# A change to a kernel

A Trainium2 kernel in Tile. Each change is traced through the code before it is run; then its result is given, and at the end why.

## The inputs

From the reference program:

~~~python
kernel_name = 'mk_prb_d2_jaxref_r8_d4d57d'
~~~

The reference program's inputs, by name, type and shape:

~~~text
L0_attn_X: float32 [8, 256, 128]
L0_attn_ln_g: float32 [128]
L0_attn_ln_b: float32 [128]
L0_attn_W_up1: float32 [256, 128]
L0_attn_conv_w: float32 [256, 1, 4]
L0_attn_conv_b: float32 [256]
L0_attn_W_ll: float32 [288, 256]
L0_attn_b_ll: float32 [288]
L0_attn_A_log: float32 [256, 16]
L0_attn_W_up2: float32 [256, 128]
L0_attn_W_down: float32 [128, 256]
L0_attn_b_down: float32 [128]
L0_ffn_Wr: float32 [128, 8]
L0_ffn_W1: float32 [8, 128, 512]
L0_ffn_b1: float32 [8, 512]
L0_ffn_W2: float32 [8, 512, 128]
L0_ffn_b2: float32 [8, 128]
L1_attn_Wq: float32 [8, 16, 16]
L1_attn_Wk: float32 [8, 16, 16]
L1_attn_Wv: float32 [8, 16, 16]
L1_attn_W1: float32 [128, 128]
L1_attn_W2: float32 [128, 128]
L1_attn_gn_w: float32 [128]
L1_attn_gn_b: float32 [128]
L1_ffn_Wr: float32 [128, 16]
L1_ffn_br: float32 [16]
L1_ffn_W1: float32 [16, 128, 512]
L1_ffn_b1: float32 [16, 512]
L1_ffn_W2: float32 [16, 512, 128]
L1_ffn_b2: float32 [16, 128]
~~~

## The kernel

This version passes the check below. Parts that the changes do not touch are left out, as marked.

~~~python
from contextlib import ExitStack
import concourse.bass as bass
import concourse.tile as tile
from concourse import mybir
from concourse.masks import make_identity
from concourse._compat import with_exitstack
F32 = mybir.dt.float32
I32 = mybir.dt.int32
BF16 = mybir.dt.bfloat16
AF = mybir.ActivationFunctionType
ALU = mybir.AluOpType
AX = mybir.AxisListType
PSUM = bass.MemoryType.PSUM
P = 128
NB = 8
L = 256
NT = NB * L
NC = NT // P
DM = 128
D = 256
ND = D // P
N = 16
K = 4
E0 = 8
CAP = 512
NS = CAP // P
DI = 512
NH = DI // P
E1 = 16
HEADS = 8
HD = DM // HEADS
EPS = 1e-5
BLK = 512
NBLK = NT // BLK
HALF = NT // 2
T1 = 2 * NT // P + E1 - 1
ROW1 = DM + 2
WB = DI + NH * DM + NH
@with_exitstack
def block_kernel(ctx: ExitStack, tc: tile.TileContext, a: dict, out: bass.AP):
    nc = tc.nc
    def bc(ap, axis, n):
        shape = list(ap.shape)
        shape.insert(axis, n)
        return ap.unsqueeze(axis).to_broadcast(shape)
    const = ctx.enter_context(tc.tile_pool(name="const", bufs=1))
    dram = ctx.enter_context(tc.tile_pool(name="dram", bufs=1, space=bass.MemoryType.DRAM))
    xn_d = dram.tile([NT, DM + E0], F32, name="xn_d")
    acc_d = dram.tile([NT, DM], F32, name="acc_d")
    xs_d = dram.tile([T1 * P, ROW1], F32, name="xs_d")
    y_d = dram.tile([2 * NT + T1 * P, DM], F32, name="y_d")
    ident = const.tile([P, P], F32, name="ident")
    make_identity(nc, ident)
    ones = const.tile([P, P], F32, name="ones")
    nc.gpsimd.memset(ones, 1.0)
    triu = const.tile([P, P], F32, name="triu")
# ... lines 57 to 59 left out
    )
    ones_b = const.tile([P, P], BF16, name="ones_b")
    nc.vector.tensor_copy(ones_b, ones)
    triu_b = const.tile([P, P], BF16, name="triu_b")
    nc.vector.tensor_copy(triu_b, triu)
    eps_t = const.tile([P, 1], F32, name="eps_t")
    nc.gpsimd.memset(eps_t, EPS)
    iota_i = const.tile([P, P], I32, name="iota_i")
    nc.gpsimd.iota(iota_i, pattern=[[1, P]], base=0, channel_multiplier=0)
    iota_f = const.tile([P, P], F32, name="iota_f")
    nc.vector.tensor_copy(iota_f, iota_i)
    tok_i = const.tile([P, 2, NC], I32, name="tok_i")
    nc.gpsimd.iota(tok_i[:, 0, :], pattern=[[P, NC]], base=0, channel_multiplier=0)
    nc.gpsimd.iota(tok_i[:, 1, :], pattern=[[0, NC]], base=0, channel_multiplier=1)
    tok_f = const.tile([P, 2, NC], F32, name="tok_f")
    nc.vector.tensor_copy(tok_f, tok_i)
    runs = const.tile([P, E0, NC], F32, name="runs")
    nc.gpsimd.memset(runs, 1.0)
    nc.gpsimd.memset(runs[:, :, 0:1], 0.0)
    runs1 = const.tile([P, E1, NC], F32, name="runs1")
    nc.gpsimd.memset(runs1, 1.0)
    nc.gpsimd.memset(runs1[:, :, 0:1], 0.0)
    zrow = const.tile([P, DM + 1], F32, name="zrow")
    nc.gpsimd.memset(zrow, 0.0)
    free_i = const.tile([P, T1], I32, name="free_i")
# ... lines 85 to 87 left out
    with nc.allow_non_contiguous_dma(reason="one word of each row"):
        unused.append(nc.scalar.dma_start(xs_v[:, :, DM + 1 :], free_i.bitcast(F32).unsqueeze(2)))
    rev_i = const.tile([P, E1], I32, name="rev_i")
    nc.gpsimd.iota(rev_i, pattern=[[-1, E1]], base=E1, channel_multiplier=0)
    rev_f = const.tile([P, E1], F32, name="rev_f")
    nc.vector.tensor_copy(rev_f, rev_i)
    def load(name, shape, src=None, pool=const):
        t = pool.tile(shape, F32, name=name + "_sb")
        nc.sync.dma_start(t, a[name] if src is None else src)
        return t
    mid = ctx.enter_context(tc.tile_pool(name="mid", bufs=1))
    gate = mid.tile([P, ND, NT], F32, name="gate")
    def after_all(i, *groups):
        for g in groups:
            for j in g:
                tc.add_manual_dep(
                    i.ins, j.ins.name,
                    mybir.DependencyInfo(mybir.DependencyClass.Sync, mybir.DependencyReason.DATA),
                    reason="rows by index",
                )
    def ln_stats(pool, src, tag):
        st = pool.tile([P, NC, 6], F32, name=f"st_{tag}")
        mv = pool.tile([P, NC, 2], F32, name=f"mv_{tag}")
        for c in range(NC):
            nc.vector.bn_stats(st[:, c, :], src[:, c, :])
            nc.vector.bn_aggr(mv[:, c, :], st[:, c, :])
        sd = pool.tile([P, NC], F32, name=f"sd_{tag}")
        nc.scalar.activation(sd, mv[:, :, 1], AF.Sqrt, bias=eps_t)
        rs = pool.tile([P, NC], F32, name=f"rs_{tag}")
        nc.vector.reciprocal(rs, sd)
        return mv, rs
    def ln_apply(dst, src, mv, rs):
        for c in range(NC):
            nc.vector.tensor_scalar(
                dst[:, c, :], src[:, c, :], mv[:, c, 0:1], rs[:, c : c + 1],
                ALU.subtract, ALU.mult,
            )
    with ExitStack() as l0:
        main = l0.enter_context(tc.tile_pool(name="main", bufs=1))
        ps_y = l0.enter_context(tc.tile_pool(name="ps_y", bufs=1, space=PSUM))
        ps_b = l0.enter_context(tc.tile_pool(name="ps_b", bufs=2, space=PSUM))
        ps_m = l0.enter_context(tc.tile_pool(name="ps_m", bufs=2, space=PSUM))
        xm = main.tile([P, ND, NT], F32, name="xm")
        delta = main.tile([P, ND, NT], F32, name="delta")
        BC = main.tile([2 * N, NT], F32, name="BC")
        sc = main.tile([P, E0, NC], F32, name="sc")
        sel = l0.enter_context(tc.tile_pool(name="sel", bufs=1))
        with ExitStack() as pre:
            prep = pre.enter_context(tc.tile_pool(name="prep", bufs=1))
            x = prep.tile([P, NC, DM], F32, name="x", tag="big", bufs=8)
# ... lines 138 to 147 left out
            wll = load("wll", [P, ND, D + 2 * N], a["wll"].rearrange("(c p) e -> p c e", p=P))
            bll_d = load("bll_d", [P, ND])
            bll_bc = load("bll_bc", [2 * N, 1])
            alog = load("alog", [P, ND, N], a["alog"].rearrange("(c p) n -> p c n", p=P))
            wdown = load("wdown", [P, ND, DM], a["wdown"].rearrange("(c p) e -> p c e", p=P))
            bdown = load("bdown", [P, DM], a["bdown"].partition_broadcast(P))
            b1_0 = load("b1_0", [P, E0, NH])
            xn = prep.tile([P, NC, DM], F32, name="xn", tag="big", bufs=8)
# ... lines 156 to 159 left out
            xh = prep.tile([P, NC, DM], F32, name="xh", tag="big", bufs=8)
            mv, rs = ln_stats(prep, xn, "i")
            ln_apply(xh, xn, mv, rs)
            nc.gpsimd.tensor_add(x, x, xn)
            nc.gpsimd.tensor_add(x, x, bc(bdown, 1, NC))
            nc.sync.dma_start(acc_d.rearrange("(c p) d -> p c d", p=P), x)
            xnT = prep.tile([P, NT], F32, name="xnT", tag="big", bufs=8)
            XnT = prep.tile([P, NT], F32, name="XnT")
            for q in range(4):
                pt = ps_m.tile([P, BLK], F32, name=f"pt_xn{q}", tag="m")
# ... lines 170 to 172 left out
            for q in range(4):
                pt = ps_b.tile([P, BLK], F32, name=f"pt_xh{q}", tag="b")
# ... lines 175 to 179 left out
            pl = ps_m.tile([P, NC, E0], F32, name="pl", tag="m")
# ... lines 181 to 184 left out
            mx = prep.tile([P, NC], F32, name="mx")
            nc.vector.tensor_reduce(mx, pl, AX.X, ALU.max)
            ex = prep.tile([P, NC, E0], F32, name="ex")
            nc.vector.tensor_tensor(ex, pl, bc(mx, 2, E0), ALU.subtract)
            nc.scalar.activation(ex, ex, AF.Exp)
            sm = prep.tile([P, NC], F32, name="sm")
# ... lines 191 to 195 left out
            thr = sel.tile([P, E0], I32, name="thr")
            nc.vector.memset(thr, 0)
            for bit in range(28, -1, -2):
                cand = sel.tile([P, 3, E0], I32, name=f"cand{bit}", tag="cand", bufs=2)
# ... lines 200 to 203 left out
                ge = sel.tile([P, 3, E0, NC], F32, name=f"ge{bit}", tag="ge", bufs=2)
# ... lines 205 to 208 left out
                cp = sel.tile([P, 3, E0], F32, name=f"cp{bit}", tag="cp", bufs=2)
                nc.vector.tensor_reduce(cp, ge, AX.X, ALU.add)
                pc = ps_m.tile([P, 3, E0], F32, name=f"pc{bit}", tag="m")
# ... lines 212 to 215 left out
                keep = sel.tile([P, 3, E0], I32, name=f"keep{bit}", tag="keep", bufs=2)
# ... lines 217 to 220 left out
            def before(v, tag):
                inc = sel.tile([P, E0, NC], F32, name=f"inc_{tag}")
                nc.vector.tensor_tensor_scan(
                    inc.rearrange("p e c -> p (e c)"), runs.rearrange("p e c -> p (e c)"),
                    v.rearrange("p e c -> p (e c)"), 0.0, ALU.mult, ALU.add,
                )
                nc.vector.tensor_sub(inc, inc, v)
                pp = ps_m.tile([P, E0, NC], F32, name=f"pp_{tag}", tag="m")
                ppf = pp.rearrange("p e c -> p (e c)")
                nc.tensor.matmul(ppf, triu, v.rearrange("p e c -> p (e c)"), start=True, stop=False)
                nc.tensor.matmul(ppf, ones, inc.rearrange("p e c -> p (e c)"), start=False, stop=True)
                return pp
            gt = sel.tile([P, E0, NC], F32, name="gt")
            nc.vector.tensor_tensor(gt, sc, thr_b, ALU.is_gt)
            eq = sel.tile([P, E0, NC], F32, name="eq")
            nc.vector.tensor_tensor(eq, sc, thr_b, ALU.is_equal)
            cgt = sel.tile([P, E0], F32, name="cgt")
            nc.vector.tensor_reduce(cgt, gt, AX.X, ALU.add)
            pc = ps_m.tile([P, E0], F32, name="pcg", tag="m")
            nc.tensor.matmul(pc, ones, cgt, start=True, stop=True)
            room = sel.tile([P, E0], F32, name="room")
            nc.vector.tensor_scalar(room, pc, -1.0, float(CAP), ALU.mult, ALU.add)
            pe = before(eq, "eq")
            fit = sel.tile([P, E0, NC], F32, name="fit")
# ... lines 245 to 248 left out
            slot = sel.tile([P, E0, NC], F32, name="slot")
            nc.vector.tensor_scalar(slot, gt, -4096.0, 4096.0, ALU.mult, ALU.add)
            nc.vector.tensor_add(slot, slot, pp)
            slot_i = sel.tile([P, E0, NC], I32, name="slot_i")
            nc.vector.tensor_copy(slot_i, slot)
            half_i = sel.tile([P, E0, NC], I32, name="half_i")
            nc.vector.tensor_scalar(half_i, slot_i, 7, None, ALU.logical_shift_right)
            nc.vector.tensor_scalar(slot_i, slot_i, P - 1, None, ALU.bitwise_and)
            jh = sel.tile([P, E0, NC], F32, name="jh")
            nc.vector.tensor_copy(jh, half_i)
            jl = sel.tile([P, E0, NC], F32, name="jl")
            nc.vector.tensor_copy(jl, slot_i)
            XgT = sel.tile([P, E0, CAP], F32, name="XgT")
            idx = sel.tile([P, E0, NS], I32, name="idx")
            gs = sel.tile([P, E0, NS], F32, name="gs")
            for e in range(E0):
                ol = sel.tile([P, NC, P], BF16, name=f"ol{e}", tag="ol", bufs=2)
# ... lines 266 to 268 left out
                oh = sel.tile([P, NC, NS], F32, name=f"oh{e}", tag="oh", bufs=2)
# ... lines 270 to 272 left out
                rr = sel.tile([P, NC, 2, NS], BF16, name=f"rr{e}", tag="rr", bufs=2)
                for k in range(2):
                    nc.vector.tensor_mul(rr[:, :, k, :], oh, bc(tok_f[:, k, :], 2, NS))
                pi = ps_m.tile([P, 2, NS], F32, name=f"pi{e}", tag="m")
# ... lines 277 to 282 left out
                tk = sel.tile([P, NS], F32, name=f"tk{e}", tag="tk", bufs=2)
                nc.vector.tensor_copy(tk, pi[:, 0, :])
                nc.vector.tensor_add(idx[:, e, :], tk, pi[:, 1, :])
                pt = ps_m.tile([P, CAP], F32, name=f"pxg{e}", tag="m")
                for s in range(NS):
                    xg = sel.tile([P, DM + E0], F32, name=f"xg{e}_{s}", tag="xg", bufs=4)
# ... lines 289 to 295 left out
            for dc in range(ND):
                xpad = prep.tile([P, NB, L + K - 1], F32, name=f"xpad{dc}", tag="big", bufs=8)
                nc.gpsimd.memset(xpad[:, :, 0 : K - 1], 0.0)
                for q in range(NBLK):
                    pu = ps_b.tile([P, BLK], F32, name=f"pu{dc}_{q}", tag="b")
# ... lines 301 to 320 left out
                for q in range(NBLK):
                    pg = ps_b.tile([P, BLK], F32, name=f"pg{dc}_{q}", tag="b")
# ... lines 323 to 326 left out
                    last_silu = nc.scalar.activation(
                        gate[:, dc, q * BLK : (q + 1) * BLK], pg, AF.Silu
                    )
            for q in range(NBLK):
                pb = ps_b.tile([2 * N, BLK], F32, name=f"pbc{q}", tag="b")
                for kc in range(ND):
                    nc.tensor.matmul(
                        pb, wll[:, kc, D : D + 2 * N], xm[:, kc, q * BLK : (q + 1) * BLK],
                        start=(kc == 0), stop=(kc == ND - 1),
                    )
                nc.vector.tensor_scalar(
                    BC[:, q * BLK : (q + 1) * BLK], pb, bll_bc, None, ALU.add
                )
            An = main.tile([P, ND, N], F32, name="An")
            rA = main.tile([P, ND, N], F32, name="rA")
            with tc.issue_after(last_silu.ins):
                nc.scalar.activation(An, alog, AF.Exp)
                nc.vector.tensor_scalar(An, An, -1.0, None, ALU.mult)
                nc.vector.reciprocal(rA, An)
                ww, zz = [], []
                for dc in range(ND):
                    dl = delta[:, dc, :]
                    for q in range(NBLK):
                        pd = ps_b.tile([P, BLK], F32, name=f"pd{dc}_{q}", tag="b")
# ... lines 351 to 360 left out
                    z = prep.tile([P, NT], F32, name=f"z{dc}", tag="big", bufs=8)
                    nc.scalar.activation(z, dl, AF.Abs)
                    nc.scalar.activation(z, z, AF.Exp, scale=-1.0)
                    w = prep.tile([P, NT], F32, name=f"w{dc}", tag="big", bufs=8)
# ... lines 365 to 373 left out
        ffn = l0.enter_context(tc.tile_pool(name="ffn", bufs=2))
        ssm = l0.enter_context(tc.tile_pool(name="ssm", bufs=2))
        w1v = a["w1_0"]
        w2v = a["w2_0"]
        def expert_hidden(e):
            w1 = ffn.tile([P, DI], F32, name=f"w1_{e}", tag="w1")
            nc.sync.dma_start(w1, w1v[e])
            ht = ffn.tile([P, NH, CAP], F32, name=f"ht{e}", tag="ht", bufs=4)
            for hc in range(NH):
                ph = ps_m.tile([P, CAP], F32, name=f"ph{e}_{hc}", tag="m")
                nc.tensor.matmul(
                    ph, w1[:, hc * P : (hc + 1) * P], XgT[:, e, :], start=True, stop=True
                )
                g = nc.scalar.activation(
                    ht[:, hc, :], ph, AF.Gelu, bias=b1_0[:, e, hc : hc + 1]
                )
            return ht, g
        def expert_out(e, ht):
            w2 = ffn.tile([P, NH, DM], F32, name=f"w2_{e}", tag="w2")
            nc.sync.dma_start(w2, w2v[e].rearrange("(c p) m -> p c m", p=P))
            b2 = ffn.tile([1, DM], F32, name=f"b2_{e}", tag="b2")
            nc.sync.dma_start(b2, a["b2_0"][e : e + 1, :])
            for s in range(NS):
                po = ps_m.tile([P, DM], F32, name=f"po{e}_{s}", tag="m")
                for hc in range(NH):
                    nc.tensor.matmul(
                        po, ht[:, hc, s * P : (s + 1) * P], w2[:, hc, :],
                        start=(hc == 0), stop=False,
                    )
                nc.tensor.matmul(
                    po, ones[0:1, :], b2, start=False, stop=True
                )
                oc = ffn.tile([P, DM], F32, name=f"oc{e}_{s}", tag="oc", bufs=4)
                nc.vector.tensor_scalar(oc, po, gs[:, e, s : s + 1], None, ALU.mult)
                yield oc, s
        def scatter(e, s, oc):
            nc.gpsimd.indirect_dma_start(
                out=acc_d,
                out_offset=bass.IndirectOffsetOnAxis(ap=idx[:, e, s : s + 1], axis=0),
                in_=oc, in_offset=None, compute_op=ALU.add,
            )
        def outputs(group):
            for e, ht in group:
                for oc, s in expert_out(e, ht):
                    scatter(e, s, oc)
                    yield
        last_exp = None
        last_gelu = None
        todo = iter(())
        G = E0 // 2
        for hf in range(2):
            t0 = hf * HALF
            py = ps_y.tile([P, ND, HALF], F32, name=f"py{hf}", tag="y")
            for n in range(N):
                rows = []
                for r, tag in ((n, "Bb"), (N + n, "Cb")):
                    row = ssm.tile([P, HALF], F32, name=f"{tag}{hf}_{n}", tag=tag)
                    for q in range(2):
                        pb = ps_b.tile([P, BLK], F32, name=f"p{tag}{hf}_{n}_{q}", tag="b")
                        nc.tensor.matmul(
                            pb, ident[0 : 2 * N, r : r + 1].to_broadcast([2 * N, P]),
                            BC[:, t0 + q * BLK : t0 + (q + 1) * BLK], start=True, stop=True,
                        )
                        nc.scalar.copy(row[:, q * BLK : (q + 1) * BLK], pb)
                    rows.append(row)
                Bb, Cb = rows
                for dc in range(ND):
                    u = ssm.tile([P, HALF], F32, name=f"u{hf}_{n}_{dc}", tag="u")
                    nc.gpsimd.tensor_mul(u, xm[:, dc, t0 : t0 + HALF], Bb)
                    ab = ssm.tile([P, HALF], F32, name=f"ab{hf}_{n}_{dc}", tag="ab", bufs=3)
                    ctxm = tc.issue_after(last_gelu.ins) if last_gelu else ExitStack()
                    with ctxm:
                        last_exp = nc.scalar.activation(
                            ab, delta[:, dc, t0 : t0 + HALF], AF.Exp,
                            scale=An[:, dc, n : n + 1],
                        )
                    nc.vector.scalar_tensor_tensor(u, ab, -1.0, u, ALU.add, ALU.mult)
                    nc.vector.memset(
                        ab.rearrange("p (b l) -> p b l", l=L)[:, :, 0:1], 0.0
                    )
                    h = ssm.tile([P, HALF], F32, name=f"h{hf}_{n}_{dc}", tag="h")
                    nc.vector.tensor_tensor_scan(h, ab, u, 0.0, ALU.mult, ALU.add)
                    nc.vector.scalar_tensor_tensor(
                        h, h, rA[:, dc, n : n + 1], Cb, ALU.mult, ALU.mult
                    )
                    for q in range(2):
                        nc.tensor.matmul(
                            py[:, dc, q * BLK : (q + 1) * BLK], ident,
                            h[:, q * BLK : (q + 1) * BLK],
                            start=(n == 0), stop=(n == N - 1),
                        )
                    next(todo, None)
                if (hf, n) in ((0, N - 1), (1, N // 2 - 1)):
                    for _ in todo:
                        pass
                    g0 = hf * G
                    group = []
                    with tc.issue_after(last_exp.ins):
                        for e in range(g0, g0 + G):
                            ht, last_gelu = expert_hidden(e)
                            group.append((e, ht))
                    todo = outputs(group)
            for dc in range(ND):
                nc.vector.tensor_mul(
                    gate[:, dc, t0 : t0 + HALF], py[:, dc, :], gate[:, dc, t0 : t0 + HALF]
                )
        for _ in todo:
            pass
    main = ctx.enter_context(tc.tile_pool(name="main1", bufs=1))
    work = ctx.enter_context(tc.tile_pool(name="work1", bufs=2))
    ps_a = ctx.enter_context(tc.tile_pool(name="ps_a", bufs=4, space=PSUM))
    ps_r = ctx.enter_context(tc.tile_pool(name="ps_r", bufs=1, space=PSUM))
    ps_h = ctx.enter_context(tc.tile_pool(name="ps_h", bufs=2, space=PSUM))
    ps_o = ctx.enter_context(tc.tile_pool(name="ps_o", bufs=1, space=PSUM))
    vz = [
        gate.rearrange("p c (o n) -> p (c o) n", o=2),
        main.tile([P, 4, HEADS * P], F32, name="vz"),
    ]
    nc.gpsimd.memset(vz[1], 0.0)
    x1 = main.tile([P, NC, DM], F32, name="x1")
    accv = acc_d.rearrange("(c p) d -> p c d", p=P)
    nc.sync.dma_start(x1, accv)
    for q in range(4):
        px = ps_a.tile([P, 4, DM], F32, name=f"px{q}", tag="a")
        for j in range(4):
            c = 4 * q + j
            for dc in range(ND):
                nc.tensor.matmul(
                    px[:, j, :], gate[:, dc, c * P : (c + 1) * P], wdown[:, dc, :],
                    start=(dc == 0), stop=(dc == ND - 1),
                )
        nc.vector.tensor_add(x1[:, 4 * q : 4 * q + 4, :], x1[:, 4 * q : 4 * q + 4, :], px)
# ... lines 506 to 514 left out
    gn_w = load("gn_w", [P, 1])
# ... lines 516 to 518 left out
    nc.gpsimd.memset(vz[0], 0.0)
    pw = ps_a.tile([P, P], F32, name="pw", tag="a")
    nc.tensor.matmul(pw, wvT, cen, start=True, stop=True)
    wv = const.tile([P, P], F32, name="wv")
    nc.scalar.copy(wv, pw)
    xk = main.tile([P, NC, 2, ROW1], F32, name="xk")
# ... lines 525 to 527 left out
    xnT = main.tile([P, NT], F32, name="xn1T")
    for q in range(4):
        pt = ps_a.tile([P, BLK], F32, name=f"pt1_{q}", tag="a")
# ... lines 531 to 533 left out
    pl = ps_a.tile([P, NC, E1], F32, name="pl1", tag="a")
    for c in range(NC):
        nc.tensor.matmul(pl[:, c, :], xnT[:, c * P : (c + 1) * P], wr1, start=True, stop=True)
    pr = main.tile([P, NC, E1], F32, name="pr")
    nc.vector.tensor_add(pr, pl, bc(br1, 1, NC))
    mx = main.tile([P, NC], F32, name="mx1")
# ... lines 540 to 542 left out
    sm = main.tile([P, NC], F32, name="sm1")
# ... lines 544 to 546 left out
    left = main.tile([P, NC, E1], F32, name="left")
    nc.vector.tensor_copy(left, pr)
    gates, hits = [], []
    for k in range(2):
        g = main.tile([P, NC], F32, name=f"gate1_{k}")
        nc.vector.tensor_reduce(g, left, AX.X, ALU.max)
        hit = main.tile([P, NC, E1], F32, name=f"hit{k}")
# ... lines 554 to 561 left out
    mark = main.tile([P, E1, NC], F32, name="mark")
# ... lines 563 to 565 left out
    inc = main.tile([P, E1, NC], F32, name="inc1")
# ... lines 567 to 570 left out
    mark_b = main.tile([P, E1, NC], BF16, name="mark_b")
    nc.vector.tensor_copy(mark_b, mark)
    last_b = main.tile([P, E1], BF16, name="last_b")
    nc.vector.tensor_copy(last_b, inc[:, :, NC - 1])
    exc_b = main.tile([P, E1, NC], BF16, name="exc_b")
    nc.vector.tensor_sub(exc_b, inc, mark)
    pn = ps_a.tile([P, E1], F32, name="pn1", tag="a")
    nc.tensor.matmul(pn, ones_b, last_b, start=True, stop=True)
    pp = ps_a.tile([P, E1, NC], F32, name="pp1", tag="a")
# ... lines 580 to 582 left out
    tl_i = main.tile([P, E1], I32, name="tl_i")
    nc.vector.tensor_scalar(tl_i, pn, float(P - 1), None, ALU.add)
    nc.vector.tensor_scalar(tl_i, tl_i, 7, None, ALU.logical_shift_right)
    tl = main.tile([P, E1], F32, name="tl")
    nc.vector.tensor_copy(tl, tl_i)
    end = main.tile([P, E1], F32, name="end")
    nc.vector.tensor_tensor_scan(end, ones[:, 0:E1], tl, 0.0, ALU.mult, ALU.add)
    base = main.tile([P, E1], F32, name="base")
    nc.vector.tensor_sub(base, end, tl)
    place = main.tile([P, E1, NC], F32, name="place")
# ... lines 593 to 595 left out
    tb = main.tile([P, T1, E1], F32, name="tb")
    nc.vector.tensor_tensor(tb, bc(end, 1, T1), bc(iota_f[:, 0:T1], 2, E1), ALU.is_le)
    bank_f = main.tile([P, T1], F32, name="bank_f")
    nc.vector.tensor_reduce(bank_f, tb, AX.X, ALU.add)
    bank_i = main.tile([P, T1], I32, name="bank_i")
    nc.vector.tensor_scalar(bank_i, bank_f, float(E1 - 1), None, ALU.min)
    pos = []
    for k in range(2):
        nc.vector.tensor_mul(hits[k], hits[k], place.rearrange("p e c -> p c e"))
        t = main.tile([P, NC], I32, name=f"pos{k}")
        with nc.allow_low_precision(reason="whole numbers below 2 ** 24"):
# ... lines 607 to 626 left out
    gt1 = main.tile([P, NC, E1], F32, name="gt1")
    nc.vector.tensor_mul(gt1, pr, mark.rearrange("p e c -> p c e"))
    gT = main.tile([E1, NT], F32, name="gT")
    for q in range(4):
        pt = ps_a.tile([E1, BLK], F32, name=f"pgt{q}", tag="a")
# ... lines 632 to 634 left out
    sg = main.tile([P, NT], F32, name="sg")
    for q in range(NBLK):
        pg = ps_a.tile([P, BLK], F32, name=f"pgl{q}", tag="a")
# ... lines 638 to 640 left out
    def project_qk(q):
        for g in range(2):
            for nm, w in (("q", wq[g]), ("k", wk[g])):
                t = main.tile([P, BLK], F32, name=f"{nm}T{g}_{q}", tag=f"{nm}T{g}", bufs=2)
                pq = ps_a.tile([P, BLK], F32, name=f"p{nm}{g}_{q}", tag="a")
                nc.tensor.matmul(pq, w, xnT[:, q * BLK : (q + 1) * BLK], start=True, stop=True)
                nc.scalar.copy(t, pq)
                qk[q, nm, g] = t
    def project_v(q):
        pv = ps_a.tile([P, 4, DM], F32, name=f"pv{q}", tag="a")
        for j in range(4):
            c = 4 * q + j
            nc.tensor.matmul(pv[:, j, :], xnT[:, c * P : (c + 1) * P], wv, start=True, stop=True)
        nc.scalar.copy(
            vz[q % 2].rearrange("p c (h e) -> p c h e", e=P)[:, :, :, 0:HD],
            pv.rearrange("p c (h e) -> p c h e", e=HD),
        )
    G = 4
    AHEAD = 6
    def rows(g):
        n = min(G, T1 - G * g)
        t = work.tile([P, G, ROW1], F32, name=f"xt{g}", tag="xt")
        after_all(nc.sync.dma_start(t[:, 0:n, :], xs_v[:, G * g : G * g + n, :]), unused, sent)
        return t
    def weights(t):
        w = work.tile([P, WB], F32, name=f"wb{t}", tag="wb", bufs=AHEAD)
        b = nc.sync.value_load(bank_i[0:1, t : t + 1], min_val=0, max_val=E1 - 1)
        nc.sync.dma_start(w, a["bank"][bass.ds(b, 1)].rearrange("o p d -> (o p) d"))
        return w
    def banks():
        ws = [weights(t) for t in range(AHEAD)]
        xt = [rows(0)]
        yield
        for t in range(T1):
            if t % G == 0 and t + G < T1:
                xt.append(rows(t // G + 1))
            bank_tile(t, xt[t // G][:, t % G, :], ws[t])
            if t + AHEAD < T1:
                ws.append(weights(t + AHEAD))
            yield
    put = []
    def bank_tile(t, xr, w):
        pt = ps_h.tile([P, P], F32, name=f"pxt{t}", tag="h")
        nc.tensor.transpose(pt, xr[:, 0:DM], ident)
        xT = work.tile([P, P], F32, name=f"xT{t}", tag="xT")
        nc.vector.tensor_copy(xT, pt)
        ph = ps_h.tile([P, NH, P], F32, name=f"ph1_{t}", tag="h")
# ... lines 688 to 691 left out
        hid = work.tile([P, NH, P], F32, name=f"hid{t}", tag="hid")
# ... lines 693 to 697 left out
        py = ps_o.tile([P, DM], F32, name=f"py1_{t}", tag="o")
# ... lines 699 to 703 left out
        yo = work.tile([P, DM], F32, name=f"yo{t}", tag="yo", bufs=4)
# ... lines 705 to 714 left out
    def scores(b, g):
        b0 = (b % 2) * L
        st = []
        ps = [ps_a.tile([P, 3 * P], F32, name=f"ps{b}_{g}_{i}", tag="a") for i in range(4)]
# ... lines 719 to 732 left out
        for i in range(4):
            t = work.tile([P, 3 * P], F32, name=f"st{b}_{g}_{i}", tag="st", bufs=8)
# ... lines 735 to 752 left out
    def norm(q, pret):
        cols = slice(q * BLK, (q + 1) * BLK)
        sq = work.tile([P, BLK], F32, name=f"sq{q}", tag="sq", bufs=1)
        nc.scalar.activation(sq, pret, AF.Square)
        rt = work.tile([P, BLK], F32, name=f"rt{q}", tag="rt", bufs=1)
        nc.scalar.activation(rt, pret, AF.Copy, scale=1.0)
        yield
        pvar = ps_a.tile([P, BLK], F32, name=f"pvar{q}", tag="a")
        nc.tensor.matmul(pvar, avg, sq, start=True, stop=True)
        sd = work.tile([P, BLK], F32, name=f"sd{q}", tag="sd", bufs=1)
        nc.scalar.activation(sd, pvar, AF.Sqrt, bias=eps_t)
        nc.vector.reciprocal(sd, sd)
        nc.vector.scalar_tensor_tensor(rt, rt, gn_w, sd, ALU.mult, ALU.mult)
# ... lines 766 to 769 left out
        pf = ps_a.tile([P, 4, DM], F32, name=f"pf{q}", tag="a")
# ... lines 771 to 777 left out
    bank = banks()
# ... lines 779 to 781 left out
    FIRST, LAST = 6, 14
# ... lines 783 to 786 left out
    for i in range(2 * NB + 1):
        new = None
        if i < 2 * NB:
            b, g = divmod(i, 2)
            if i % 4 == 0:
                pret = ps_r.tile([P, BLK], F32, name=f"pret{b // 2}", tag="r")
# ... lines 793 to 804 left out
        if waiting is not None:
            values(*waiting)
            if (i - 1) % 4 == 3:
                posts.append(norm((i - 1) // 4, waiting[3]))
                next(posts[-1])
        waiting = new
    for p in posts:
        for _ in p:
# ... lines 813 to 815 left out
    for q in range(4):
        y = work.tile([P, 2, 4, DM], F32, name=f"y{q}", tag="y")
        for k in range(2):
            after_all(nc.sync.dma_start(y[:, k], yv[:, k, 4 * q : 4 * q + 4, :]), put)
        xq = x1[:, 4 * q : 4 * q + 4, :]
# ... lines 821 to 823 left out
def _decay():
    import numpy as np
    lin = np.linspace(np.log(1.0 / 512.0), np.log(1.0 / 32.0), HEADS)
    gammas = (1.0 - np.exp(lin)).astype(np.float32).astype(np.float64)
    diff = np.arange(L)[None, :] - np.arange(P)[:, None]
    d = np.where(
        diff[None] >= 0, gammas[:, None, None] ** np.maximum(diff, 0)[None], 0.0
    ).astype(np.float32)
    return np.ascontiguousarray(np.concatenate([d, d[:, :, :P]], axis=2).transpose(1, 0, 2))
def _columns(v, *lead):
    import numpy as np
    v = np.asarray(v)
    v = v.reshape(*v.shape[:-1], -1, P)
    return np.ascontiguousarray(np.moveaxis(v, -1, 0))
def _heads(w, spread):
    import numpy as np
    w = np.asarray(w)
    bd = np.zeros((P, P), w.dtype)
    for h in range(HEADS):
        if spread is None:
            bd[h * HD : (h + 1) * HD, h * HD : (h + 1) * HD] = w[h]
        elif h % 2 == spread:
            c = 32 * (h // 2)
            bd[h * HD : (h + 1) * HD, c : c + HD] = w[h]
    return bd
def _mean():
    import numpy as np
    return np.kron(np.eye(HEADS), np.full((HD, HD), 1.0 / HD)).astype(np.float32)
def _banks(w1, b1, w2):
    import numpy as np
    w1, b1, w2 = np.asarray(w1), np.asarray(b1), np.asarray(w2)
    w2 = w2.reshape(E1, NH, P, DM).transpose(0, 2, 1, 3).reshape(E1, P, NH * DM)
    return np.ascontiguousarray(
        np.concatenate([w1, w2, b1.reshape(E1, NH, P).transpose(0, 2, 1)], axis=2)
    )
# ... lines 859 to 862 left out
    wll, bll = np.asarray(i["L0_attn_W_ll"]), np.asarray(i["L0_attn_b_ll"])
# ... lines 864 to 899 left out
def kernel(**inputs):
# ... lines 901 to 904 left out
    for name, v in _layout(inputs).items():
        arrays[f"in_{name}_dram"] = v
        args[name] = nc.dram_tensor(
            f"in_{name}_dram", v.shape, mybir.dt.from_np(v.dtype), kind="ExternalInput"
        ).ap()
    out = nc.dram_tensor("out_0_dram", (NT, DM), F32, kind="ExternalOutput").ap()
# ... lines 911 to 915 left out
~~~

## The check

Each version is built for the chip and then run in the instruction-level simulator with its race detector on. The run must end, and the outputs must be finite and agree with the reference within bounds. A version can fail by a data race, a semaphore race, a deadlock, NaN or inf, wrong values, a read of memory that it has not written, or a refusal by the build. The simulator fills memory that was never written with NaN and refuses most reads of bytes that still belong to an earlier tile. Tile gives a tile its slot at its first write; tiles of one tag take their slots in the order in which the code first writes them, while other ready work may be reordered; a deadlock over slots is found when the kernel is built. The race detector takes semaphore waits and drains, with what follows from them, as order. Queue order serves between TensorE's matmuls and transposes, except in the row-tile case below; on another engine it does not order a compute instruction's write after an earlier compute instruction's read, whatever the distance. It also counts as data races, when nothing orders them, two engines on one PSUM bank and 32-partition quadrant, reads included; two matmuls from different row tiles of one tiling mode into one bank and quadrant; and two Pool instructions in which different Q7 cores both read or both write the same 16 partitions, the cores being counted from each operand's start partition. A wait on an engine's compute instruction covers its earlier compute instructions. Most reads of SBUF or PSUM bytes last written under another tensor's name are refused, padding included.

## Change 1, to the kernel above

~~~diff
--- before.py
+++ after.py
@@ -32,7 +32,9 @@
 EPS = 1e-5
 BLK = 512
 NBLK = NT // BLK
-HALF = NT // 2
+NHF = 2
+NQ = N // NHF
+BK = 32
 T1 = 2 * NT // P + E1 - 1
 ROW1 = DM + 2
 WB = DI + NH * DM + NH
@@ -48,6 +50,8 @@
     xn_d = dram.tile([NT, DM + E0], F32, name="xn_d")
     acc_d = dram.tile([NT, DM], F32, name="acc_d")
     xs_d = dram.tile([T1 * P, ROW1], F32, name="xs_d")
+    C_d = dram.tile([NB, N * L], F32, name="C_d")
+    gate_d = dram.tile([ND, P, NT], F32, name="gate_d")
     y_d = dram.tile([2 * NT + T1 * P, DM], F32, name="y_d")
     ident = const.tile([P, P], F32, name="ident")
     make_identity(nc, ident)
@@ -57,6 +61,10 @@
     nc.gpsimd.affine_select(
         out=triu, in_=ones, compare_op=ALU.is_gt, fill=0.0, base=0,
         pattern=[[1, P]], channel_multiplier=-1,
+    )
+    eye = const.tile([P, BK], F32, name="eye")
+    nc.vector.tensor_reduce(
+        eye, ident.rearrange("p (r j) -> p j r", j=BK), AX.X, ALU.add
     )
     ones_b = const.tile([P, P], BF16, name="ones_b")
     nc.vector.tensor_copy(ones_b, ones)
@@ -96,7 +104,7 @@
         nc.sync.dma_start(t, a[name] if src is None else src)
         return t
     mid = ctx.enter_context(tc.tile_pool(name="mid", bufs=1))
-    gate = mid.tile([P, ND, NT], F32, name="gate")
+    ypr = mid.tile([P, NC, DM], F32, name="ypr")
     def after_all(i, *groups):
         for g in groups:
             for j in g:
@@ -125,15 +133,18 @@
     with ExitStack() as l0:
         main = l0.enter_context(tc.tile_pool(name="main", bufs=1))
         ps_y = l0.enter_context(tc.tile_pool(name="ps_y", bufs=1, space=PSUM))
-        ps_b = l0.enter_context(tc.tile_pool(name="ps_b", bufs=2, space=PSUM))
+        ps_x = l0.enter_context(tc.tile_pool(name="ps_x", bufs=1, space=PSUM))
         ps_m = l0.enter_context(tc.tile_pool(name="ps_m", bufs=2, space=PSUM))
-        xm = main.tile([P, ND, NT], F32, name="xm")
         delta = main.tile([P, ND, NT], F32, name="delta")
-        BC = main.tile([2 * N, NT], F32, name="BC")
+        xT = main.tile([P, NB, 2, D], F32, name="xT")
+        BT = main.tile([P, NB, 2, N], F32, name="BT")
+        dg = main.tile([P, ND, N, P], F32, name="dg")
         sc = main.tile([P, E0, NC], F32, name="sc")
         sel = l0.enter_context(tc.tile_pool(name="sel", bufs=1))
         with ExitStack() as pre:
             prep = pre.enter_context(tc.tile_pool(name="prep", bufs=1))
+            ps_b = pre.enter_context(tc.tile_pool(name="ps_b", bufs=4, space=PSUM))
+            xm = prep.tile([P, ND, NT], F32, name="xm")
             x = prep.tile([P, NC, DM], F32, name="x", tag="big", bufs=8)
             xv = a["x"].rearrange("(c p) d -> p c d", p=P)
             for q in range(4):
@@ -147,7 +158,10 @@
             conv_b = load("conv_b", [P, ND])
             wll = load("wll", [P, ND, D + 2 * N], a["wll"].rearrange("(c p) e -> p c e", p=P))
             bll_d = load("bll_d", [P, ND])
-            bll_bc = load("bll_bc", [2 * N, 1])
+            bll_c = load("bll_c", [N, 1], a["bll_bc"][N:, :])
+            bll_b = load(
+                "bll_b", [P, N], a["bll_bc"][0:N, :].rearrange("n o -> (n o)").partition_broadcast(P)
+            )
             alog = load("alog", [P, ND, N], a["alog"].rearrange("(c p) n -> p c n", p=P))
             wdown = load("wdown", [P, ND, DM], a["wdown"].rearrange("(c p) e -> p c e", p=P))
             bdown = load("bdown", [P, DM], a["bdown"].partition_broadcast(P))
@@ -162,7 +176,7 @@
             ln_apply(xh, xn, mv, rs)
             nc.gpsimd.tensor_add(x, x, xn)
             nc.gpsimd.tensor_add(x, x, bc(bdown, 1, NC))
-            nc.sync.dma_start(acc_d.rearrange("(c p) d -> p c d", p=P), x)
+            acc0 = nc.sync.dma_start(acc_d.rearrange("(c p) d -> p c d", p=P), x)
             xnT = prep.tile([P, NT], F32, name="xnT", tag="big", bufs=8)
             XnT = prep.tile([P, NT], F32, name="XnT")
             for q in range(4):
@@ -324,25 +338,52 @@
                         pg, wup2[:, dc * P : (dc + 1) * P], XnT[:, q * BLK : (q + 1) * BLK],
                         start=True, stop=True,
                     )
-                    last_silu = nc.scalar.activation(
-                        gate[:, dc, q * BLK : (q + 1) * BLK], pg, AF.Silu
-                    )
+                    gt = prep.tile([P, BLK], F32, name=f"gt{dc}_{q}", tag="gt", bufs=2)
+                    last_silu = nc.scalar.activation(gt, pg, AF.Silu)
+                    nc.sync.dma_start(gate_d[dc, :, q * BLK : (q + 1) * BLK], gt)
+            C = prep.tile([N, NT], F32, name="C", tag="big", bufs=8)
             for q in range(NBLK):
-                pb = ps_b.tile([2 * N, BLK], F32, name=f"pbc{q}", tag="b")
+                pb = ps_b.tile([N, BLK], F32, name=f"pbc{q}", tag="b")
                 for kc in range(ND):
                     nc.tensor.matmul(
-                        pb, wll[:, kc, D : D + 2 * N], xm[:, kc, q * BLK : (q + 1) * BLK],
+                        pb, wll[:, kc, D + N :], xm[:, kc, q * BLK : (q + 1) * BLK],
                         start=(kc == 0), stop=(kc == ND - 1),
                     )
                 nc.vector.tensor_scalar(
-                    BC[:, q * BLK : (q + 1) * BLK], pb, bll_bc, None, ALU.add
-                )
+                    C[:, q * BLK : (q + 1) * BLK], pb, bll_c, None, ALU.add
+                )
+            nc.sync.dma_start(
+                C_d.rearrange("b (n l) -> n b l", l=L), C.rearrange("n (b l) -> n b l", l=L)
+            )
+            xs = xm.rearrange("p d (b m c) -> p d b c m", b=NB, c=2)
+            pbt = ps_x.tile([P, NB, 2, N], F32, name="pbt", tag="x")
+            for b in range(NB):
+                px = ps_b.tile([P, 2, D], F32, name=f"pxT{b}", tag="b")
+                for c in range(2):
+                    for kc in range(ND):
+                        nc.tensor.matmul(
+                            px[:, c, kc * P : (kc + 1) * P], xs[:, kc, b, c], ident,
+                            start=True, stop=True,
+                        )
+                        nc.tensor.matmul(
+                            pbt[:, b, c, :], xs[:, kc, b, c], wll[:, kc, D : D + N],
+                            start=(kc == 0), stop=(kc == ND - 1),
+                        )
+                nc.scalar.copy(xT[:, b], px)
+            nc.vector.tensor_add(
+                BT.rearrange("p b c n -> p (b c) n"), pbt.rearrange("p b c n -> p (b c) n"),
+                bc(bll_b, 1, 2 * NB),
+            )
             An = main.tile([P, ND, N], F32, name="An")
             rA = main.tile([P, ND, N], F32, name="rA")
             with tc.issue_after(last_silu.ins):
                 nc.scalar.activation(An, alog, AF.Exp)
                 nc.vector.tensor_scalar(An, An, -1.0, None, ALU.mult)
                 nc.vector.reciprocal(rA, An)
+                for dc in range(ND):
+                    nc.gpsimd.tensor_tensor(
+                        dg[:, dc], bc(ident, 1, N), bc(rA[:, dc, :], 2, P), ALU.mult
+                    )
                 ww, zz = [], []
                 for dc in range(ND):
                     dl = delta[:, dc, :]
@@ -373,12 +414,13 @@
                     nc.vector.tensor_sub(dl, dl, zz[dc])
         ffn = l0.enter_context(tc.tile_pool(name="ffn", bufs=2))
         ssm = l0.enter_context(tc.tile_pool(name="ssm", bufs=2))
+        ps_v = l0.enter_context(tc.tile_pool(name="ps_v", bufs=1, space=PSUM))
         w1v = a["w1_0"]
         w2v = a["w2_0"]
         def expert_hidden(e):
             w1 = ffn.tile([P, DI], F32, name=f"w1_{e}", tag="w1")
             nc.sync.dma_start(w1, w1v[e])
-            ht = ffn.tile([P, NH, CAP], F32, name=f"ht{e}", tag="ht", bufs=4)
+            ht = ffn.tile([P, NH, CAP], F32, name=f"ht{e}", tag="ht")
             for hc in range(NH):
                 ph = ps_m.tile([P, CAP], F32, name=f"ph{e}_{hc}", tag="m")
                 nc.tensor.matmul(
@@ -404,14 +446,20 @@
                     po, ones[0:1, :], b2, start=False, stop=True
                 )
                 oc = ffn.tile([P, DM], F32, name=f"oc{e}_{s}", tag="oc", bufs=4)
-                nc.vector.tensor_scalar(oc, po, gs[:, e, s : s + 1], None, ALU.mult)
+                nc.scalar.activation(oc, po, AF.Copy, scale=gs[:, e, s : s + 1])
                 yield oc, s
+        added = []
         def scatter(e, s, oc):
-            nc.gpsimd.indirect_dma_start(
+            i = nc.gpsimd.indirect_dma_start(
                 out=acc_d,
                 out_offset=bass.IndirectOffsetOnAxis(ap=idx[:, e, s : s + 1], axis=0),
                 in_=oc, in_offset=None, compute_op=ALU.add,
             )
+            if added:
+                tc.declare_no_dep(i.ins, group="added", reason="an expert's rows are all different")
+            after_all(i, [acc0], added[4 * (e - 1) : 4 * e] if e else [])
+            tc.add_to_no_dep_group("added", i.ins)
+            added.append(i)
         def outputs(group):
             for e, ht in group:
                 for oc, s in expert_out(e, ht):
@@ -420,63 +468,92 @@
         last_exp = None
         last_gelu = None
         todo = iter(())
-        G = E0 // 2
-        for hf in range(2):
-            t0 = hf * HALF
-            py = ps_y.tile([P, ND, HALF], F32, name=f"py{hf}", tag="y")
-            for n in range(N):
-                rows = []
-                for r, tag in ((n, "Bb"), (N + n, "Cb")):
-                    row = ssm.tile([P, HALF], F32, name=f"{tag}{hf}_{n}", tag=tag)
-                    for q in range(2):
-                        pb = ps_b.tile([P, BLK], F32, name=f"p{tag}{hf}_{n}_{q}", tag="b")
-                        nc.tensor.matmul(
-                            pb, ident[0 : 2 * N, r : r + 1].to_broadcast([2 * N, P]),
-                            BC[:, t0 + q * BLK : t0 + (q + 1) * BLK], start=True, stop=True,
-                        )
-                        nc.scalar.copy(row[:, q * BLK : (q + 1) * BLK], pb)
-                    rows.append(row)
-                Bb, Cb = rows
+        G = 2
+        AFTER = {8: 0, 13: 2, 18: 4, 23: 6}
+        unit = 0
+        py = None
+        for b in range(NB):
+            t0 = b * L
+            gt = ssm.tile([P, ND, L], F32, name=f"gt{b}", tag="gt")
+            nc.sync.dma_start(gt, gate_d[:, :, t0 : t0 + L].rearrange("c p l -> p c l"))
+            py = ps_y.tile([P, ND, L], F32, name=f"py{b}", tag="y")
+            for nh in range(NHF):
+                n0 = nh * NQ
+                Cb = ssm.tile([P, NQ, L], F32, name=f"Cb{b}_{nh}", tag="Cb")
+                nc.sync.dma_start(
+                    Cb.rearrange("p n l -> p (n l)"),
+                    C_d[b, n0 * L : (n0 + NQ) * L].partition_broadcast(P),
+                )
+                Bd = ssm.tile([P, 2, BK, NQ], F32, name=f"Bd{b}_{nh}", tag="Bd")
+                for c in range(2):
+                    nc.gpsimd.tensor_tensor(
+                        Bd[:, c], bc(eye, 2, NQ), bc(BT[:, b, c, n0 : n0 + NQ], 1, BK), ALU.mult
+                    )
                 for dc in range(ND):
-                    u = ssm.tile([P, HALF], F32, name=f"u{hf}_{n}_{dc}", tag="u")
-                    nc.gpsimd.tensor_mul(u, xm[:, dc, t0 : t0 + HALF], Bb)
-                    ab = ssm.tile([P, HALF], F32, name=f"ab{hf}_{n}_{dc}", tag="ab", bufs=3)
+                    pv = ps_v.tile([P, 4, BK, 2, NQ], F32, name=f"pv{b}_{nh}_{dc}", tag="v")
+                    for c in range(2):
+                        for r in range(4):
+                            rows = slice(r * BK, (r + 1) * BK)
+                            nc.tensor.matmul(
+                                pv[:, r, :, c, :], xT[rows, b, c, dc * P : (dc + 1) * P],
+                                Bd[rows, c], start=True, stop=True,
+                            )
+                    ab = ssm.tile([P, NQ, L], F32, name=f"ab{b}_{nh}_{dc}", tag="ab")
                     ctxm = tc.issue_after(last_gelu.ins) if last_gelu else ExitStack()
                     with ctxm:
-                        last_exp = nc.scalar.activation(
-                            ab, delta[:, dc, t0 : t0 + HALF], AF.Exp,
-                            scale=An[:, dc, n : n + 1],
+                        for n in range(NQ):
+                            last_exp = nc.scalar.activation(
+                                ab[:, n, :], delta[:, dc, t0 : t0 + L], AF.Exp,
+                                scale=An[:, dc, n0 + n : n0 + n + 1],
+                            )
+                    h = ssm.tile([P, NQ, L], F32, name=f"h{b}_{nh}_{dc}", tag="h", bufs=3)
+                    nc.vector.scalar_tensor_tensor(
+                        h, ab, -1.0, pv.rearrange("p r j c n -> p n (r j c)"),
+                        ALU.add, ALU.mult,
+                    )
+                    nc.vector.memset(ab[:, :, 0:1], 0.0)
+                    hf, af = (t.rearrange("p n l -> p (n l)") for t in (h, ab))
+                    nc.vector.tensor_tensor_scan(hf, af, hf, 0.0, ALU.mult, ALU.add)
+                    k = 2
+                    nc.vector.tensor_mul(h[:, :k], h[:, :k], Cb[:, :k])
+                    nc.gpsimd.tensor_mul(h[:, k:], h[:, k:], Cb[:, k:])
+                    for n in range(NQ):
+                        m = nc.tensor.matmul(
+                            py[:, dc, :], dg[:, dc, n0 + n, :], h[:, n, :],
+                            start=(nh == 0 and dc == 0 and n == 0),
+                            stop=(nh == NHF - 1 and dc == ND - 1 and n == NQ - 1),
                         )
-                    nc.vector.scalar_tensor_tensor(u, ab, -1.0, u, ALU.add, ALU.mult)
-                    nc.vector.memset(
-                        ab.rearrange("p (b l) -> p b l", l=L)[:, :, 0:1], 0.0
-                    )
-                    h = ssm.tile([P, HALF], F32, name=f"h{hf}_{n}_{dc}", tag="h")
-                    nc.vector.tensor_tensor_scan(h, ab, u, 0.0, ALU.mult, ALU.add)
-                    nc.vector.scalar_tensor_tensor(
-                        h, h, rA[:, dc, n : n + 1], Cb, ALU.mult, ALU.mult
-                    )
-                    for q in range(2):
-                        nc.tensor.matmul(
-                            py[:, dc, q * BLK : (q + 1) * BLK], ident,
-                            h[:, q * BLK : (q + 1) * BLK],
-                            start=(n == 0), stop=(n == N - 1),
-                        )
-                    next(todo, None)
-                if (hf, n) in ((0, N - 1), (1, N // 2 - 1)):
-                    for _ in todo:
-                        pass
-                    g0 = hf * G
-                    group = []
-                    with tc.issue_after(last_exp.ins):
-                        for e in range(g0, g0 + G):
-                            ht, last_gelu = expert_hidden(e)
-                            group.append((e, ht))
-                    todo = outputs(group)
-            for dc in range(ND):
-                nc.vector.tensor_mul(
-                    gate[:, dc, t0 : t0 + HALF], py[:, dc, :], gate[:, dc, t0 : t0 + HALF]
-                )
+                        if nh == 0 and n == 0 and dc == 0:
+                            opens = m
+                        elif nh == 0 and n == 0:
+                            tc.add_manual_dep(
+                                m.ins, opens.ins.name,
+                                mybir.DependencyInfo(
+                                    mybir.DependencyClass.NoSync, mybir.DependencyReason.DATA
+                                ),
+                                reason="opens the bank",
+                            )
+                    for _ in range(2):
+                        next(todo, None)
+                    if unit in AFTER:
+                        for _ in todo:
+                            pass
+                        group = []
+                        with tc.issue_after(last_exp.ins):
+                            for e in range(AFTER[unit], AFTER[unit] + G):
+                                ht, last_gelu = expert_hidden(e)
+                                group.append((e, ht))
+                        todo = outputs(group)
+                    unit += 1
+            nc.vector.tensor_mul(gt, py, gt)
+            po = ps_x.tile([P, 2, DM], F32, name=f"pyo{b}", tag="x")
+            for c in range(2):
+                for dc in range(ND):
+                    nc.tensor.matmul(
+                        po[:, c, :], gt[:, dc, c * P : (c + 1) * P], wdown[:, dc, :],
+                        start=(dc == 0), stop=(dc == ND - 1),
+                    )
+            nc.scalar.copy(ypr[:, 2 * b : 2 * b + 2, :], po)
         for _ in todo:
             pass
     main = ctx.enter_context(tc.tile_pool(name="main1", bufs=1))
@@ -485,24 +562,15 @@
     ps_r = ctx.enter_context(tc.tile_pool(name="ps_r", bufs=1, space=PSUM))
     ps_h = ctx.enter_context(tc.tile_pool(name="ps_h", bufs=2, space=PSUM))
     ps_o = ctx.enter_context(tc.tile_pool(name="ps_o", bufs=1, space=PSUM))
-    vz = [
-        gate.rearrange("p c (o n) -> p (c o) n", o=2),
-        main.tile([P, 4, HEADS * P], F32, name="vz"),
-    ]
-    nc.gpsimd.memset(vz[1], 0.0)
+    vz = [main.tile([P, 4, HEADS * P], F32, name=f"vz{i}") for i in range(2)]
+    for t in vz:
+        nc.gpsimd.memset(t, 0.0)
     x1 = main.tile([P, NC, DM], F32, name="x1")
     accv = acc_d.rearrange("(c p) d -> p c d", p=P)
-    nc.sync.dma_start(x1, accv)
+    after_all(nc.sync.dma_start(x1, accv), added)
     for q in range(4):
-        px = ps_a.tile([P, 4, DM], F32, name=f"px{q}", tag="a")
-        for j in range(4):
-            c = 4 * q + j
-            for dc in range(ND):
-                nc.tensor.matmul(
-                    px[:, j, :], gate[:, dc, c * P : (c + 1) * P], wdown[:, dc, :],
-                    start=(dc == 0), stop=(dc == ND - 1),
-                )
-        nc.vector.tensor_add(x1[:, 4 * q : 4 * q + 4, :], x1[:, 4 * q : 4 * q + 4, :], px)
+        xq = x1[:, 4 * q : 4 * q + 4, :]
+        nc.vector.tensor_add(xq, xq, ypr[:, 4 * q : 4 * q + 4, :])
     wr1 = load("wr1", [P, E1])
     br1 = load("br1", [P, E1], a["br1"].partition_broadcast(P))
     wq = [load(f"wq{g}", [P, P]) for g in range(2)]
@@ -516,7 +584,6 @@
     gn_b = load("gn_b", [P, 1])
     decay = load("decay", [P, HEADS, 3 * P], pool=main)
     b2_1 = load("b2_1", [E1, DM])
-    nc.gpsimd.memset(vz[0], 0.0)
     pw = ps_a.tile([P, P], F32, name="pw", tag="a")
     nc.tensor.matmul(pw, wvT, cen, start=True, stop=True)
     wv = const.tile([P, P], F32, name="wv")
@@ -759,10 +826,9 @@
         yield
         pvar = ps_a.tile([P, BLK], F32, name=f"pvar{q}", tag="a")
         nc.tensor.matmul(pvar, avg, sq, start=True, stop=True)
-        sd = work.tile([P, BLK], F32, name=f"sd{q}", tag="sd", bufs=1)
-        nc.scalar.activation(sd, pvar, AF.Sqrt, bias=eps_t)
-        nc.vector.reciprocal(sd, sd)
-        nc.vector.scalar_tensor_tensor(rt, rt, gn_w, sd, ALU.mult, ALU.mult)
+        nc.scalar.activation(sq, pvar, AF.Sqrt, bias=eps_t)
+        nc.vector.reciprocal(sq, sq)
+        nc.vector.scalar_tensor_tensor(rt, rt, gn_w, sq, ALU.mult, ALU.mult)
         nc.vector.scalar_tensor_tensor(
             sg[:, cols], rt, gn_b, sg[:, cols], ALU.add, ALU.add
         )
~~~

### Trace

1. The hunks in order.
- Constants: `HALF` goes; `NHF = 2`, `NQ = 8`, `BK = 32`.
- DRAM tiles `C_d` [8, 4096] and `gate_d` [2, 128, 2048].
- `eye` [128, 32], reduced from `ident` on VectorE.
- `gate` is replaced by `ypr` [128, 16, 128].
- PSUM: `ps_x` (bufs 1) is new, `ps_b` moves into `pre` with bufs 4. SBUF: `xT`, `BT`, `dg` in `main`; `xm` in `prep`.
- `bll_c`, `bll_b` replace `bll_bc`.
- `acc0` names the store of `acc_d`.
- Silu goes to tag "gt", then `gate_d`; `C` (tag "big") goes to `C_d`; `px` (tag "b") and `pbt` (tag "x") fill `xT`, `BT`.
- `dg` is written on GpSimd.
- `ps_v` is new; "ht" drops to 2 bufs.
- `oc` moves to ScalarE; scatters get manual dependencies.
- The scan loop is rewritten: `gt`, `py`, `Cb`, `Bd`, `pv`, `ab`, `h`, `po`.
- `vz` become two own tiles; `x1` adds `ypr`.
- The late `vz[0]` memset goes; `norm` reuses `sq` for `sd`.

2. PSUM banks. `py` [128, 2, 256] is 2048 B, one bank. Tag "x": `pbt` 256 words and `po` 256 words, one bank. `ps_m` two banks. During `pre`: 1 + 1 + 2 + 4 = 8. `pv` is 4·32·2·8 = 2048 words = 8192 B, four banks, opened after `pre` releases `ps_b`: again 8. It fits exactly.

3. SBUF in `pre`, KiB per partition. `main`: delta 16, xT 16, BT 1, dg 16, sc 0.5, about 50, against 16+16+8+0.5 before: +9. `prep`: xm +16, gt +4. `mid`: 8 instead of 16, −8. Net growth is about 21. Old terms: "big" slots sized by `xpad`, 8·259·4 = 8288 B, times 8 = 65; XnT 8; `sel`: XgT 16, ol 8, ge 3, xg 2, inc and masks about 6, about 36; constants at least 14. Old total: at least 41 + 16 + 75 + 36 + 14 = 182; new at least about 203 against about 208. In bytes, where sizes are printed: main 50944, mid 8192, big 66304, XnT 8192, xm 16384, gt 4096, together 154112. Adding about 36 KiB for `sel`, at least 14 for constants and 2 for small `prep` tiles gives at least about 207400 of about 212,800. Some loads (lines 138 to 147) are left out, so the sum cannot be closed; it is tight but under on what is printed.

4. SBUF after `pre`: `ffn` w1 4, ht 16, w2 4, b2 1, oc 2 = 27. `ssm`: gt 4, Cb 16, Bd 4, ab 16, h 24 = 64. With main 50, mid 8, sel 36, constants at least 14: about 199 or more. This fits.

5. `xT` and `BT`. `xs[:, kc, b, c]` holds times t = 2m + c, free step 2, 128 columns as stationary operand. Each `px` block is a single start/stop matmul; clearing bits leaves data. In `pbt`, each (b, c) group runs kc = 0, 1 before the next group starts, and `px` lies in another pool's bank. Accumulation is right.

6. `pv` values. `eye[p, j]` = 1 for p % 32 = j. With `rows` = 32r..32r+31, out[d, j, n] = x[d, 2(32r+j)+c]·B[n]. The flat index (r j c) = 64r + 2j + c equals t. The indexing closes. The rearrange "(r j c)" merges steps 512, 16, 8 into one step of 8, which is uniform.

7. Does `pv` break the row-tile rule? The Trainium skill, "PSUM — Partial Sum Buffer", warns that different row tiles may not write one bank at once. `pv[:, r]` is 32·2·8 = 512 words, exactly bank r. Row tile r, at partitions 32r, writes bank r only, for c = 0 and c = 1 alike. Both writes to a bank come from the same row tile, so queue order serves. The next `pv` in the single slot waits for the VectorE read of all four banks, which waited on all eight matmuls. Each output is 256 columns within one bank, as 32 runs of 8. Start partition 96 is among those that the Trainium skill, "TensorE: Matmul & The Clock Gate", lists. The c = 1 start clears bits only; the c = 0 data stays.

8. The `h` chain. `scalar_tensor_tensor` has one PSUM input and writes all of `h`. The memset of `ab[:, :, 0:1]` follows that read on the same engine; Tile tracks the write after the read on that tile. Zero at l = 0 resets the scan for each n. The scan `tensor_tensor_scan(hf, af, hf, ...)` runs in place with identical patterns: each element is read before it is written. VectorE takes `h[:, :2]` and GpSimd `h[:, 2:]`, disjoint; all Pool operands start at partition 0, so the same cores serve the same partitions.

9. `py` accumulation: both dc halves share one bank. Trip nh=0, dc=0, n=0 starts, clearing the bits of the whole bank on four quadrants. Trip nh=0, dc=1, n=0 has no start, finds columns 256..511 clear and overwrites; the manual edge "opens the bank" holds it behind the opener. Later matmuls add. No other start reaches this bank before nh=1, dc=1, n=7. `dg[p, dc, n, q]` = ident·rA is diagonal and supplies the old `rA` factor. One group spanning two column ranges rests on the bit rule, which the simulator follows.

10. `po` groups for c = 0, 1 run one after the other; `ypr` chunk 2b + c is tokens 256b + 128c onward, matching `x1`. All 16 chunks are written by b = 7. `gate_d` and `C_d` are written whole in `pre` before their loads.

11. Slots. Units run 0..31; groups open after 8, 13, 18, 23. Each has 8 yields; units 9..12 consume 2 each, so both "ht" slots have their readers written before unit 13 asks for new ones. The last group drains in units 24..27. The Gelus follow `last_exp`, the next Exps follow `last_gelu`, and the `oc` copies need only `po` and "oc" slots freed by scatters. No cycle appears.

12. Scatters. `added` fills in order e, s, so `added[4(e-1):4e]` is the previous expert's four. Expert e waits for all of e−1, and transitively for earlier ones and `acc0`; `x1` waits on all 32. Can the four scatters of one expert race? They are unordered: `declare_no_dep` removes the edges. Their rows are distinct slots of one expert, each a distinct token provided all 512 slots fill, which `room` = CAP − count(gt) and `fit` arrange; part of that is left out. Copy with a pointer `scale` is a per-partition operand ScalarE takes.

13. Tail. Both `vz` are zeroed before `project_v`, covering the removed memset. In `norm`, Sqrt overwrites `sq` after waiting on `pvar`, whose matmul read `sq`. The name `gt` is rebound after the selection code has used it.

14. Weighing. No printed line gives a certain fault. Open risks, in order of meeting: SBUF space in `pre`, within about 5 KiB; the operand forms of `pv`; the unordered scatters into `acc_d`. The riskiest new access is the row-tiled write to `pv`, closed by the shape `[P, 4, BK, 2, NQ]` giving each r its own bank. The version is expected to pass.

Verdict before the run: it passes the check (chance of passing: 62 in 100).

### Result

The version failed with a data race.

~~~text
RaceCondition: Single-core race (core 0)
READ(acc_d_61) without proper synchronization with prior op WRITE(acc_d_61) that updates DMASW1_49 to 80, but this READ only waited on DMASW1_49 >= 64. Both are SDMA packets (numbered per (queue, engine) ring, over the whole run, in the order their producers registered them): prior is packet #33 on SWDGE queue 0 (qPoolDynamic) engine 1; current is packet #36 on SWDGE queue 0 (qPoolDynamic) engine 15: different SDMA engines of one queue, and nothing but a waited semaphore orders packets across engines. Remedy: wait the earlier DMA's semaphore before issuing the later one, or keep every packet o [cut]
Prior Instruction I-1757 :  PL DMACopy wait:S[Activation_49]>=133 out=[dt.float32@acc_d_61_set:[[128, 2048], [1, 128]]] in=[dt.float32@oc0_1_1753_set:[[128, 128], [1, 128]], dt.int32@idx_662_set+1:[[32, 128], [1, 1]], R[Pool_last_index_1755]] queue=qPoolDynamic mode=Copy oob_is_err=True cce_op=AluOpType.add single_packet=False ant_dge_precooked=False  update:S[DMASW1_49]+=16
Current Instruction I-1863 :  PL DMACopy wait:S[Activation_49]>=159 out=[dt.float32@acc_d_61_set:[[128, 2048], [1, 128]]] in=[dt.float32@oc1_0_1859_set:[[128, 128], [1, 128]], dt.int32@idx_662_set+4:[[32, 128], [1, 1]], R[Pool_last_index_1861]] queue=qPoolDynamic mode=Copy oob_is_err=True cce_op=AluOpType.add single_packet=False ant_dge_precooked=False  update:S[DMASW4_49]+=16
~~~

## Trying a fix

The prior DMA, `oc0_1`, is expert 0's second scatter; it raises DMASW1_49 to 80. The current one, `oc1_0`, is expert 1's first; its accumulate reads `acc_d` having waited only for 64 there. Both experts may pick one token, so their rows can meet. `oc0_0` is covered through the reuse of one of four "oc" slots; `oc0_1` is not. `after_all` names `added[0:4]`, yet no such wait appears. Every scatter joins the one group "added", and each later scatter declares no dependency on it, likely discarding also the manual edges to previous experts. The declared reason holds only within one expert. A repair can limit the exemption to that expert. Groups per expert do so, and leave `s == 0` undeclared, without serializing its four scatters. The remedy line is cut.

~~~diff
--- before.py
+++ after.py
@@ -456,8 +456,8 @@
                 in_=oc, in_offset=None, compute_op=ALU.add,
             )
-            if added:
-                tc.declare_no_dep(i.ins, group="added", reason="an expert's rows are all different")
+            if s:
+                tc.declare_no_dep(i.ins, group=f"added{e}", reason="an expert's rows are all different")
             after_all(i, [acc0], added[4 * (e - 1) : 4 * e] if e else [])
-            tc.add_to_no_dep_group("added", i.ins)
+            tc.add_to_no_dep_group(f"added{e}", i.ins)
             added.append(i)
         def outputs(group):
~~~

The previous expert's scatters are now outside the current group, so the manual edges and the tracked ones should both become waits. The four scatters of one expert stay unordered, which is sound if their rows differ; the message names none of those pairs. No memory is added and every edge points backward in program order. Remaining risks are how the tracker treats several groups on one tensor, and a later fault hidden in the scan or tail. Passing is more likely than not. Chance of passing: 74 in 100.

The patched version passed the check.

The run confirms that groups per expert, with `if s:`, remove the reported race and that no later fault shows; the patched version was not run on a chip. The patch cures the fault and keeps one expert's four scatters unordered. That one expert's rows all differ rests partly on left-out lines of the selection, so the exemption that stays cannot be fully checked from the print. The run does not show whether the manual edges or Tile's own tracking supply the waits; that the old group discarded the manual edges, and that `oc0_0` was covered by slot reuse, remain inferences. No other printed place needs mending.

## Why change 1 failed

The rule, from the Trainium skill, "DMA: Bandwidth & Descriptors": a DMA that reads what an earlier DMA wrote must wait for the earlier one's completion semaphore, and an accumulate reads its destination. The kernel before the change declared nothing in `scatter`, so Tile's tracking of `acc_d` ordered the scatters.

A chip could give wrong sums (not run): that page says an addition landing during another accumulate is lost, and two experts, each taking 512 of 2048 tokens, may pick the same row.

The trace in hindsight. Step 12 went wrong: "Expert e waits for all of e−1, and transitively for earlier ones and `acc0`". It assumed that the edges from `after_all` survive a `declare_no_dep` on the same pair, then tested only "the four scatters of one expert". It never listed the members of the group. At e = 1, s = 0 these are the very instructions `added[0:4]` that `after_all` names, for the guard is `if added:`, not a test of `s`.

Step 1 reduced the hunk to "scatters get manual dependencies", omitting the exemption. Step 14 did list the unordered scatters as an open risk, last in its order of meeting, but took `pv` as the riskiest access. Its "No printed line gives a certain fault" did not hold: the guard and the single group that the patch replaces are both printed. The patched version changes neither `pv` nor any allocation, and it passed.

To carry over. Where a change adds `declare_no_dep` to accesses of one tensor, list the members of the group at the first trip past each boundary (here a new expert) and check that the stated reason holds for every pair. Do not count on a manual edge to an instruction that the same call has declared independent.
